# Transformer block: layer norms, QK-normalised attention, feed-forward with low-rank experts

A Trainium2 kernel in raw Bass, and a series of changes to it. Each change is traced through the code, then its result is given.

The kernel runs one instruction stream per engine in a single block, and explicit semaphores order everything across engines. Tokens are normalised, transposed through PSUM and split into high and low parts `xh` and `xl`; each product of split operands is then formed by `three`, which sums three high and low matmuls. Phase A projects queries and keys for two heads at a time into banks `4 * par + g`; the scalar engine squares each bank and the vector engine then stores it. The attention steps use banks 0 to 3 for scores, 4 and 5 for transposed probabilities, and 6 and 7 for values and outputs. The last two steps are written out by hand with `N = 4 * PAIRS - 2`, and the normalisation and feed-forward tail reuses the same eight banks.

## The inputs

The reference program's inputs, by name, type and shape:

~~~text
L0_attn_hidden_states: float32 [2, 512, 512]
L0_attn_Wq: float32 [512, 4096]
L0_attn_bq: float32 [4096]
L0_attn_Wk: float32 [512, 4096]
L0_attn_bk: float32 [4096]
L0_attn_Wv: float32 [512, 4096]
L0_attn_bv: float32 [4096]
L0_attn_Wo: float32 [4096, 512]
L0_attn_bo: float32 [512]
L0_attn_gq: float32 [4096]
L0_attn_gk: float32 [4096]
L0_ffn_W_base: float32 [512, 512]
L0_ffn_b_base: float32 [512]
L0_ffn_W_gate: float32 [8, 512]
L0_ffn_W_thr: float32 [1, 512]
L0_ffn_b_thr: float32 [1]
L0_ffn_A: float32 [8, 16, 512]
L0_ffn_B: float32 [8, 512, 16]
~~~

## The kernel

This version passes the check below. Parts that the changes do not touch are left out, as marked.

~~~python
from contextlib import ExitStack
import concourse.bass as bass
from concourse import mybir
F32 = mybir.dt.float32
F32R = mybir.dt.float32r
ALU = mybir.AluOpType
ACT = mybir.ActivationFunctionType
AX = mybir.AxisListType
P = 128
def build(nc, x, w_qk, w_v, w_o, tables, bo, w_base, w_in, b_t, b_base, b_thr, out):
    NT = x.shape[0]
    D = x.shape[2]
    C = D // P
    HEADS = w_qk.shape[0]
    INNER = HEADS * P
    PAIRS = HEADS // 2
    TB = NT // 2
    S = TB * P
    TOK = NT * P
    E = 8
    R = P // E
    IN = P + E + 1
    WIDE = 2 * P
    LN_EPS, RMS_EPS = 1e-5, 1e-6
    SCORE_SCALE = float(P) ** -0.5
    assert C == TB == 4 and S == 512
    BY_BATCH = [(par, g) for b in range(2) for par in range(2) for g in (2 * b, 2 * b + 1)]
    q_k_scratch = nc.dram_tensor("q_k_scratch", [HEADS, P, 2, TOK], F32, kind="Internal").ap()
    with ExitStack() as ctx:
        def sb(name, shape, dt=F32, stack=ctx):
            return stack.enter_context(nc.sbuf_tensor(name, shape, dt))
        def sem(name):
            return ctx.enter_context(nc.semaphore(name))
        ps = ctx.enter_context(nc.psum_tensor("ps", [P, 8, 512], F32))
        SCORE, TRANS, WORK = 0, 4, 6
        X = (0, 1, 2, 3, 2, 3, 6, 7)
        LAST_TRANS = (4, 5, 0, 1)
        Z = ((4, 5, 6, 7), (7, 2, 3, 6))
        HIDDEN = (2, 0)
        BASE = ((0, 1, 4, 5), (4, 5, 6, 7))
        HW = (6, 2)
        y = sb("y", [P, NT, D])
        xh = sb("xh", [P, C, TOK], F32R)
        xl = sb("xl", [P, C, TOK], F32R)
        ident = sb("ident", [P, P])
        ones = sb("ones", [P, P])
        tab = sb("tab", [P, 5, HEADS])
        wv_stage = sb("wv_stage", [P, C, 2 * P])
        wv_hi = sb("wv_hi", [P, 2, C, 2 * P], F32R)
        wv_lo = sb("wv_lo", [P, 2, C, 2 * P], F32R)
        wo_stage = sb("wo_stage", [P, 2, D])
# ... lines 52 to 90 left out
        def factors(b, w):
            return rms_row[:, w, b * S:(b + 1) * S]
# ... lines 93 to 181 left out
        def f32(ap):
            return ap.bitcast(F32)
        block = ctx.enter_context(nc.Block())
        @block.sync
        def _(sp):
            def load_wa(h, par):
                return sp.dma_start(wa_stage[:, par], w_qk[bass.ds(h, 1)].rearrange(
                    "a p w c n -> p (a w) c n")).then_inc(wa_loaded[par], 16)
# ... lines 190 to 201 left out
            def phase_a(i, by_batch=False, last=False):
                for par in range(2):
                    if not last:
                        sp.wait_ge(wa_lo_ready, 2 * i + par + 1)
                        load_wa(2 * i + 2 + par, par)
                    sp.wait_ge(qk_out_ready, 8 * i + (6 + 2 * par if by_batch else 4 * par + 4))
                    sp.dma_start(q_k_scratch[bass.ds(2 * i + par, 1)].rearrange("a p w n -> p (a w) n"),
                                 qk_out[:, par]).then_inc(stored[par], 16)
# ... lines 210 to 212 left out
            def load_qk(pair, s):
                src = q_k_scratch[bass.ds(2 * pair + s % 2, 1), :, :, (s // 2) * S:(s // 2 + 1) * S]
                sp.dma_start(qk_in[:, s], src.rearrange("a p w n -> p (a w) n")).then_inc(qk_loaded[s], 16)
# ... lines 216 to 255 left out
        def _(pool):
            pool.memset(ident[:, :], 0.0).then_inc(const_ready, 1)
            pool.memset(ones[:, :], 1.0).then_inc(const_ready, 1)
            pool.memset(minus_half[:, :], -0.5).then_inc(const_ready, 1)
# ... lines 260 to 263 left out
            def inverse_root(dst, src, done):
                roots[0] += 1
                pool.wait_ge(var_ready, roots[0])
                pool.tensor_tensor(dst, src, minus_half[:, 0:src.shape[1]], ALU.pow).then_inc(done, 1)
            def ln_roots(stage, t, k):
                inverse_root(rstd[:, stage, t:t + k], var_eps[:, stage, t:t + k], rstd_ready)
# ... lines 270 to 273 left out
            def phase_a(i, first=False):
                for par in range(2):
                    h = 2 * i + par
                    pool.wait_ge(acc_ready, 2 * h + 4)
                    for w in range(2):
                        pool.wait_ge(sq_ready, 5 + 2 * par + w if first else 4 * h + 3 + w)
                        pool.tensor_tensor(acc[:, w, :], acc[:, w, :], squares[:, par, w, :],
                                           ALU.add).then_inc(acc_ready, 1)
            def split_weights(hi_ready, lo_ready, count, lo, stage, hi):
                pool.wait_ge(hi_ready, count)
                pool.tensor_tensor(lo, stage, f32(hi), ALU.subtract).then_inc(lo_ready, 1)
            def split_wv(pair, slot, c):
                split_weights(wv_hi_ready, wv_lo_ready, 2 * pair + c // 2 + 1,
                              wv_lo[:, slot, c:c + 2, :], wv_stage[:, c:c + 2, :], wv_hi[:, slot, c:c + 2, :])
            def split_wo(pair, slot, h):
                split_weights(wo_hi_ready, wo_lo_ready, 2 * pair + h + 1,
                              wo_lo[:, slot, h, :], wo_stage[:, h, :], wo_hi[:, slot, h, :])
# ... lines 291 to 302 left out
            def rms_roots(b):
                cols = slice(NT * b, NT * b + NT)
                inverse_root(rms[:, cols], sq_eps[:, cols], rms_ready)
            def scale_qk(p, s):
                b = s // 2
                pool.wait_ge(qk_loaded[s], 16 * p + 16)
                pool.tensor_tensor(qk_in[:, s], qk_in[:, s], rms_row[:, :, b * S:(b + 1) * S],
                                   ALU.mult).then_inc(qk_scaled, 1)
            def low_qk(s, m):
                pool.wait_ge(qk_hi_ready, m + 1)
                pool.tensor_tensor(qk_lo[:, s % 2], qk_in[:, s], f32(qk_hi[:, s % 2]),
                                   ALU.subtract).then_inc(qk_lo_ready, 1)
            def prepare_qk(p, s, m):
                scale_qk(p, s)
                low_qk(s, m)
# ... lines 318 to 349 left out
            pool.tensor_tensor(bt_lo, bt_stage[:, :], f32(bt_hi), ALU.subtract).then_inc(ffn_lo_ready, 1)
            def add_x(b):
                for t in range(TB * b + 1, TB * b + TB, 2):
                    pool.wait_ge(y_normed, t - b)
                    pool.tensor_tensor(y[:, t, :], y[:, t, :], x_again[:, t, :], ALU.add).then_inc(x_added, 1)
            def add_ffn(t):
                pool.wait_ge(ffn_normed, t + 1)
                pool.tensor_tensor(y[:, t, :], y[:, t, :], x_again[:, t, :], ALU.add).then_inc(out_ready[0], 1)
            ln_roots(1, 0, TB)
            pool.wait_ge(x_reloaded, 16 * NT)
            add_x(0)
            ln_roots(2, 0, TB)
            ln_roots(1, TB, TB)
            add_x(1)
            ln_roots(2, TB, TB)
            ln_roots(3, 0, TB)
# ... lines 366 to 370 left out
                    add_ffn(TB)
        @block.scalar
        def _(act):
            def split_wa(par, count):
                act.wait_ge(wa_loaded[par], count)
                act.activation(wa_hi[:, par], wa_stage[:, par], ACT.Copy).then_inc(wa_hi_ready, 1)
            def norm_x(b):
                act.wait_ge(nmr_ready, b + 1)
                for t in range(TB * b, TB * b + TB, 2):
                    act.activation(y[:, t, :], y[:, t, :], ACT.Identity, bias=nmr[:, 0, t:t + 1],
                                   scale=rstd[:, 0, t:t + 1]).then_inc(x_normed[0], 1)
            def high_x(b):
                for t in range(TB * b, TB * b + TB):
                    act.wait_ge(x_turned, t + 1)
                    act.activation(xh[:, :, t * P:(t + 1) * P],
                                   ps[:, X[t], :].rearrange("p (c n) -> p c n", c=C), ACT.Copy).then_inc(xh_ready, 1)
            split_wa(0, 16)
            norm_x(0)
            high_x(0)
            split_wa(1, 16)
            act.wait_ge(tab_loaded, 16)
            norm_x(1)
            def bias_columns(h, par):
                act.activation(q_k_bias[:, par, :], tab[:, 0:2, bass.ds(h, 1)].rearrange(
                    "p w a -> p (w a)"), ACT.Copy).then_inc(bias_ready, 1)
            def square(par, g, count):
                w, b = g % 2, g // 2
                act.wait_ge(qk_product, count)
                act.activation(squares[:, par, w, b * S:(b + 1) * S], ps[:, 4 * par + g, :],
                               ACT.Square, bias=q_k_bias[:, par, w:w + 1]).then_inc(sq_ready, 1)
            bias_columns(0, 0)
            bias_columns(1, 1)
            act.wait_ge(bias_ready, 2)
            for pos, (par, g) in enumerate(BY_BATCH):
                square(par, g, pos + 1)
                if pos == 2:
                    high_x(1)
                if pos == 5:
                    split_wa(0, 32)
            def phase_a(i):
                for par in range(2):
                    split_wa(1 - par, 16 * (i + 1 + par))
                    bias_columns(2 * i + par, par)
                    act.wait_ge(bias_ready, 2 * i + par + 1)
                    act.wait_ge(acc_ready, 4 * i + 2 * par + 2)
                    for g in range(4):
                        square(par, g, 8 * i + 4 * par + g + 1)
            def split_wv(pair, slot, c):
                act.activation(wv_hi[:, slot, c:c + 2, :], wv_stage[:, c:c + 2, :],
                               ACT.Copy).then_inc(wv_hi_ready, 1)
            def split_wo(pair, slot, h):
                act.activation(wo_hi[:, slot, h, :], wo_stage[:, h, :], ACT.Copy).then_inc(wo_hi_ready, 1)
            with act.Fori(1, PAIRS - 1) as i:
                phase_a(i)
# ... lines 425 to 434 left out
            def evacuate_v(item, tile, bank):
                act.wait_ge(v_product, item)
                act.activation(vh[:, tile:tile + 2, :], ps[:, bank, :].rearrange("p (t n) -> p t n", t=2),
                               ACT.Copy).then_inc(vh_ready, 1)
            def prepare_qk(s, m):
                act.wait_ge(qk_scaled, m + 1)
                act.activation(qk_hi[:, s % 2], qk_in[:, s], ACT.Copy).then_inc(qk_hi_ready, 1)
            def spread(b, banks):
                for w in range(2):
                    act.wait_ge(rms_spread, 2 * b + w + 1)
                    act.activation(factors(b, w), ps[:, banks[w], :],
                                   ACT.Copy).then_inc(rms_row_ready, 1)
            spread(0, (4, 5))
            square(*BY_BATCH[7], 8 * PAIRS)
# ... lines 449 to 453 left out
            act.wait_ge(stored[1], 16 * PAIRS)
            def evacuate_o(s, n, bank=WORK + 1):
                act.wait_ge(o_product, n + 1)
                sl, b = s % 2, s // 2
                act.activation(oth[:, sl, b * S:(b + 1) * S], ps[:, bank, :], ACT.Identity,
                               bias=v_bias[:, sl, :]).then_inc(oth_ready, 1)
            def exponentials(n, sl, i):
                act.wait_ge(max_ready, 4 * n + i + 1)
                act.activation(prob[:, i, :], ps[:, SCORE + i, :], ACT.Exp, bias=neg_max[:, sl, i:i + 1],
                               accum_out=row_sum[:, sl, i:i + 1]).then_inc(exp_ready, 1)
            def high_pt(n, i, bank=None):
                act.wait_ge(pt_product, 4 * n + i + 1)
                act.activation(pth[:, :, i * P:(i + 1) * P],
                               ps[:, TRANS + i % 2 if bank is None else bank, :].rearrange("p (k q) -> p k q", k=TB),
                               ACT.Copy).then_inc(pth_ready, 1)
            def v_bias_column(h, sl, n):
                act.activation(v_bias[:, sl, :], tab[:, 4, bass.ds(h, 1)], ACT.Copy).then_inc(bias_ready, 1)
                act.wait_ge(bias_ready, HEADS + n + 1)
            def step(p, s, weights, first=False):
                n = 4 * p + s
                h, b, sl = 2 * p + s % 2, s // 2, s % 2
                if not first:
                    evacuate_o((s - 1) % 4, n - 1)
                for i in range(TB):
                    exponentials(n, sl, i)
                for i in range(TB):
                    high_pt(n, i)
                    if i == 1:
                        evacuate_v(n + 3, TB * (1 - b) + 2 * sl, WORK)
# ... lines 483 to 487 left out
            def wo_pair(pair, slot):
                def both():
                    act.wait_ge(wo_loaded, 16 * pair + 16)
                    split_wo(pair, slot, 0)
                    split_wo(pair, slot, 1)
                return both
            def wv_pair(pair, slot):
                def both():
                    act.wait_ge(wv_loaded, 16 * pair + 16)
                    split_wv(pair, slot, 0)
                    split_wv(pair, slot, 2)
                return both
            def wo_part(pair, slot, h):
                def one():
                    act.wait_ge(wo_loaded, 16 * pair + 16)
                    split_wo(pair, slot, h)
                return one
            def wv_part(pair, slot, c):
                def one():
                    act.wait_ge(wv_loaded, 16 * pair + 16)
                    split_wv(pair, slot, c)
                return one
            def nothing():
                pass
            step(0, 0, wo_pair(0, 0), first=True)
            step(0, 1, wv_pair(1, 1))
            def pair_steps(p, par, last=False):
                step(p, 2, wo_part(p + 1, 1 - par, 0))
                step(p, 3, wo_part(p + 1, 1 - par, 1))
                step(p + 1, 0, nothing if last else wv_part(p + 2, par, 0))
                step(p + 1, 1, nothing if last else wv_part(p + 2, par, 2))
            with act.Fori(0, (PAIRS - 2) // 2) as i:
                pair_steps(2 * i, 0)
                pair_steps(2 * i + 1, 1)
            pair_steps(PAIRS - 2, 0, last=True)
            def ffn_weights():
                act.wait_ge(ffn_loaded, 16 * 4)
                act.activation(wb_hi, wb_stage[:, :, :], ACT.Copy).then_inc(ffn_hi_ready, 1)
                act.activation(in_hi[:, :], in_stage[:, :], ACT.Copy).then_inc(ffn_hi_ready, 1)
                act.activation(bt_hi, bt_stage[:, :], ACT.Copy).then_inc(ffn_hi_ready, 1)
            def norm_y(b):
                act.wait_ge(nmr_ready, 3 + 2 * b)
                for t in range(TB * b + 1, TB * b + TB):
                    act.activation(y[:, t, :], y[:, t, :], ACT.Identity, bias=nmr[:, 1, t:t + 1],
                                   scale=rstd[:, 1, t:t + 1]).then_inc(y_normed, 1)
            def make_z(b):
                act.wait_ge(nmr_ready, 4 + 2 * b)
                for k in range(0, TB, 2):
                    t = TB * b + k
                    if b:
                        act.wait_ge(z_turned, k + 1)
                    act.activation(z[:, k, :], y[:, t, :], ACT.Identity, bias=nmr[:, 2, t:t + 1],
                                   scale=rstd[:, 2, t:t + 1]).then_inc(z_ready[0], 1)
            def high_z(b, tiles):
                for t in (TB * b + k for k in tiles):
                    act.wait_ge(z_turned, t + 1)
                    act.activation(xh[:, :, t * P:(t + 1) * P],
                                   ps[:, Z[b][t % TB], :].rearrange("p (c n) -> p c n", c=C),
                                   ACT.Copy).then_inc(zh_ready, 1)
            def gate_exps(b):
                gb = slice(TB * b, TB * b + TB)
# ... lines 549 to 552 left out
            def high_hw(b):
                act.wait_ge(hw_turned, b + 1)
                act.activation(hw_hi[:, b, :], ps[:, HW[b], :], ACT.Copy).then_inc(hw_hi_ready, 1)
            def norm_ffn(t, count):
                act.wait_ge(nmr_ready, count)
                act.activation(x_again[:, t, :], x_again[:, t, :], ACT.Identity, bias=nmr[:, 3, t:t + 1],
                               scale=rstd[:, 3, t:t + 1]).then_inc(ffn_normed, 1)
            N = 4 * PAIRS - 2
            evacuate_o(1, N - 1)
            for i in range(TB):
                exponentials(N, 0, i)
            ffn_weights()
            v_bias_column(HEADS - 2, 0, N)
            v_bias_column(HEADS - 1, 1, N + 1)
            high_pt(N, 0)
            high_pt(N, 1)
            exponentials(N + 1, 1, 0)
            exponentials(N + 1, 1, 1)
            high_pt(N, 2)
            high_pt(N, 3)
            exponentials(N + 1, 1, 2)
            exponentials(N + 1, 1, 3)
            for i in range(TB):
                high_pt(N + 1, i, LAST_TRANS[i])
            evacuate_o(2, N)
            evacuate_o(3, N + 1, bank=WORK)
            norm_y(0)
            make_z(0)
            high_z(0, range(TB))
            norm_y(1)
            gate_exps(0)
            make_z(1)
            high_hw(0)
            high_z(1, range(TB))
            for t in range(TB):
                norm_ffn(t, 7)
            gate_exps(1)
            high_hw(1)
            for t in range(TB, NT):
                norm_ffn(t, t + 4)
        @block.tensor
        def _(pe):
            def three(outp, lhs, rhs, first, last):
                pe.matmul(outp, lhs[0], rhs[0], start=first, stop=False)
                pe.matmul(outp, lhs[0], rhs[1], start=False, stop=False)
                return pe.matmul(outp, lhs[1], rhs[0], start=False, stop=last)
            pe.wait_ge(const_ready, 4)
            def turn_x(b):
                for t in range(TB * b, TB * b + TB):
                    pe.wait_ge(x_normed[t % 2], t // 2 + 1)
                    for c in range(C):
                        ins = pe.transpose(ps[:, X[t], c * P:(c + 1) * P], y[:, t, c * P:(c + 1) * P], ident[:, :])
                    ins.then_inc(x_turned, 1)
            def q_or_k(par, g):
                w, b = g % 2, g // 2
                cols = slice(b * S, (b + 1) * S)
                for c in range(C):
                    ins = three(ps[:, 4 * par + g, :], (wa_hi[:, par, w, c], wa_lo[:, par, w, c]),
                                (xh[:, c, cols], xl[:, c, cols]), c == 0, c == C - 1)
                ins.then_inc(qk_product, 1)
            turn_x(0)
            pe.wait_ge(xl_ready, TB)
            for pos, (par, g) in enumerate(BY_BATCH):
                if pos == 0 or pos == 2:
                    pe.wait_ge(wa_lo_ready, par + 1)
                if pos == 3:
                    turn_x(1)
                if pos == 4:
                    pe.wait_ge(xl_ready, NT)
                q_or_k(par, g)
            def phase_a(i):
                for par in range(2):
                    pe.wait_ge(wa_lo_ready, 2 * i + par + 1)
                    for g in range(4):
                        q_or_k(par, g)
            with pe.Fori(1, PAIRS - 1) as i:
                phase_a(i)
            def v_item(slot, tile, bank):
                for k in range(2):
                    cols = slice((tile + k) * P, (tile + k + 1) * P)
                    for c in range(C):
                        ins = three(ps[:, bank, 2 * P * k:2 * P * (k + 1)], (xh[:, c, cols], xl[:, c, cols]),
                                    (wv_hi[:, slot, c], wv_lo[:, slot, c]), c == 0, c == C - 1)
                ins.then_inc(v_product, 1)
            def column_sums(b, bank):
                for w in range(2):
                    for t in range(TB):
                        col = NT * b + TB * w + t
                        tok = slice((TB * b + t) * P, (TB * b + t + 1) * P)
                        ins = pe.matmul(ps[:, bank, col:col + 1], acc[:, w, tok], ones[:, 0:1],
                                        start=True, stop=True)
                ins.then_inc(col_sums, 1)
            def spread(b, banks):
                for w in range(2):
                    pe.wait_ge(diag_ready, 2 * b + w + 1)
                    pe.matmul(ps[:, banks[w], :], ones[:, :], factors(b, w),
                              start=True, stop=True).then_inc(rms_spread, 1)
            done = 8 * (PAIRS - 1)
            for pos, (par, g) in enumerate(BY_BATCH):
# ... lines 652 to 654 left out
                if pos == 4:
                    pe.wait_ge(acc_ready, 2 * HEADS + 4)
                    pe.wait_ge(qk_out_ready, done + 4)
                    column_sums(0, 0)
                if pos == 6:
# ... lines 660 to 662 left out
            pe.wait_ge(acc_ready, 2 * HEADS + 8)
            pe.wait_ge(qk_out_ready, done + 8)
            column_sums(1, 2)
            v_item(0, 2, WORK + 1)
# ... lines 667 to 669 left out
            def y_item(slot, tile, bank):
                cols = slice(tile * P, (tile + 1) * P)
                for h in range(2):
                    ins = three(ps[:, bank, :], (oth[:, h, cols], otl[:, h, cols]),
                                (wo_hi[:, slot, h, :], wo_lo[:, slot, h, :]), h == 0, h == 1)
                ins.then_inc(y_product, 1)
            def scores(n, sl):
                for i in range(TB):
                    rows = slice(i * P, (i + 1) * P)
                    three(ps[:, SCORE + i, :], (qk_hi[:, sl, 0, rows], qk_lo[:, sl, 0, rows]),
                          (qk_hi[:, sl, 1, :], qk_lo[:, sl, 1, :]), True, True).then_inc(scores_ready, 1)
            def turn_probs(n, i, bank=None):
                pe.wait_ge(prob_ready, 4 * n + i + 1)
                if bank is None:
                    bank = TRANS + i % 2
                    if i >= 2:
                        pe.wait_ge(ptl_ready, 4 * n + i - 1)
                for k in range(TB):
                    ins = pe.transpose(ps[:, bank, k * P:(k + 1) * P],
                                       prob[:, i, k * P:(k + 1) * P], ident[:, :])
                ins.then_inc(pt_product, 1)
            def attend(n, sl, b, bank):
                d = slice(sl * P, (sl + 1) * P)
                for half in range(2):
                    pe.wait_ge(ptl_ready, 4 * n + 2 * half + 2)
                    cols = slice(half * 2 * P, (half + 1) * 2 * P)
                    for k in range(TB):
                        ins = three(ps[:, bank, cols], (vh[:, TB * b + k, d], vl[:, TB * b + k, d]),
                                    (pth[:, k, cols], ptl[:, k, cols]), k == 0, k == TB - 1)
                ins.then_inc(o_product, 1)
            def step(p, s, par, y_items=2, first=False):
                n = 4 * p + s
# ... lines 702 to 714 left out
                for i in range(TB):
                    turn_probs(n, i)
                    if i == 1:
                        if first:
# ... lines 719 to 733 left out
            def pair_steps(p, par):
                step(p, 2, par)
                step(p, 3, par)
                step(p + 1, 0, 1 - par)
                step(p + 1, 1, 1 - par)
# ... lines 739 to 742 left out
            N = 4 * PAIRS - 2
# ... lines 744 to 747 left out
            pe.wait_ge(vl_ready, N + 2)
            pe.wait_ge(otl_ready, N)
            pe.wait_ge(wo_lo_ready, 2 * PAIRS)
            for t, bank in enumerate((WORK, WORK + 1, TRANS, TRANS + 1)):
                y_item(1, t, bank)
            for i in range(2):
                pe.wait_ge(y_added, 2 * N + 1 + i)
                turn_probs(N, i)
            pe.wait_ge(qk_lo_ready, N + 2)
            pe.wait_ge(prob_ready, 4 * N + 4)
            scores(N + 1, 1)
            turn_probs(N, 2)
            turn_probs(N, 3)
            attend(N, 0, 1, WORK + 1)
            for i in range(TB):
                turn_probs(N + 1, i, LAST_TRANS[i])
            attend(N + 1, 1, 1, WORK)
            pe.wait_ge(otl_ready, N + 2)
            for i in range(TB):
                y_item(1, TB + i, SCORE + i)
            def turn_z(b, tiles):
                for k in tiles:
                    pe.wait_ge(z_ready[k % 2], 2 * b + k // 2 + 1)
                    for c in range(C):
                        ins = pe.transpose(ps[:, Z[b][k], c * P:(c + 1) * P],
                                           z[:, k, c * P:(c + 1) * P], ident[:, :])
                    ins.then_inc(z_turned, 1)
            def hidden(b):
                for k in range(TB):
                    t = TB * b + k
                    pe.wait_ge(zl_ready, t + 1)
                    cols = slice(t * P, (t + 1) * P)
                    half = slice(WIDE * (k % 2), WIDE * (k % 2 + 1))
                    for c in range(C):
                        rhs = slice(c * IN, c * IN + WIDE)
                        ins = three(ps[:, HIDDEN[b] + k // 2, half], (xh[:, c, cols], xl[:, c, cols]),
                                    (in_hi[:, rhs], in_lo[:, rhs]), c == 0, c == C - 1)
                ins.then_inc(hidden_ready, 1)
            def base(b, k):
                cols = slice((TB * b + k) * P, (TB * b + k + 1) * P)
                for c in range(C):
                    three(ps[:, BASE[b][k], :], (xh[:, c, cols], xl[:, c, cols]),
                          (wb_hi[:, c, :], wb_lo[:, c, :]), c == 0, False)
            def turn_hw(b):
                pe.wait_ge(hw_ready, b + 1)
                for k in range(TB):
                    ins = pe.transpose(ps[:, HW[b], k * P:(k + 1) * P], hw[:, b, k * P:(k + 1) * P], ident[:, :])
                ins.then_inc(hw_turned, 1)
            def experts(b, k):
                pe.wait_ge(hw_lo_ready, b + 1)
                cols = slice(k * P, (k + 1) * P)
                three(ps[:, BASE[b][k], :], (hw_hi[:, b, cols], hw_lo[:, b, cols]), (bt_hi, bt_lo),
                      False, True).then_inc(ffn_product, 1)
            turn_z(0, range(TB))
# ... lines 802 to 822 left out
        def _(dve):
            links, measured, roots = [0], [0], [0]
            def link(ins):
                links[0] += 1
                ins.then_inc(chain, 1)
                dve.wait_ge(chain, links[0])
            def tile_stats(src, stage, t):
                dve.bn_stats(stats[:, stage, t, :], src[:, t, :]).then_inc(stats_ready, 1)
            def tile_moments(stage, t):
                measured[0] += 1
                dve.wait_ge(stats_ready, measured[0])
                dve.bn_aggr(mv[:, stage, t, :], stats[:, stage, t, :]).then_inc(mv_ready, 1)
            def moments(src, stage, tiles, before=None):
                for j, t in enumerate(tiles):
                    if before:
                        before(t)
                    tile_stats(src, stage, t)
                    if j:
                        tile_moments(stage, tiles[j - 1])
                tile_moments(stage, tiles[-1])
            def variances(stage, t, k):
                tiles = slice(t, t + k)
                dve.wait_ge(mv_ready, measured[0])
                dve.tensor_scalar(var_eps[:, stage, tiles], mv[:, stage, tiles, 1], LN_EPS, None,
                                  ALU.add).then_inc(var_ready, 1)
            def wait_roots():
                roots[0] += 1
                dve.wait_ge(rstd_ready, roots[0])
            def offsets(stage, t, k):
                tiles = slice(t, t + k)
                wait_roots()
                dve.scalar_tensor_tensor(out=nmr[:, stage, tiles], in0=mv[:, stage, tiles, 0], scalar=-1.0,
                                         in1=rstd[:, stage, tiles], op0=ALU.mult,
                                         op1=ALU.mult).then_inc(nmr_ready, 1)
            def low_wa(par):
                dve.tensor_tensor(wa_lo[:, par], wa_stage[:, par], f32(wa_hi[:, par]),
                                  ALU.subtract).then_inc(wa_lo_ready, 1)
            def norm_x(b):
                moments(y, 0, range(TB * b, TB * b + TB), before=lambda t: dve.wait_ge(x_loaded[t], 16))
                variances(0, TB * b, TB)
                offsets(0, TB * b, TB)
                for t in range(TB * b + 1, TB * b + TB, 2):
                    dve.tensor_scalar(y[:, t, :], y[:, t, :], mv[:, 0, t, 0:1], rstd[:, 0, t:t + 1],
                                      ALU.subtract, ALU.mult).then_inc(x_normed[1], 1)
            def low_x(b):
                for t in range(TB * b, TB * b + TB):
                    dve.wait_ge(xh_ready, t + 1)
                    cols = slice(t * P, (t + 1) * P)
                    dve.tensor_tensor(xl[:, :, cols], ps[:, X[t], :].rearrange("p (c n) -> p c n", c=C),
                                      f32(xh[:, :, cols]), ALU.subtract).then_inc(xl_ready, 1)
            norm_x(0)
            dve.wait_ge(wa_hi_ready, 1)
            low_wa(0)
            low_x(0)
            dve.wait_ge(wa_hi_ready, 2)
            low_wa(1)
            norm_x(1)
            dve.wait_ge(tab_loaded, 16)
            def store_qk(par, g, h, count):
                w, b = g % 2, g // 2
                dve.wait_ge(sq_ready, count)
                dve.tensor_scalar(qk_out[:, par, w, b * S:(b + 1) * S], ps[:, 4 * par + g, :],
                                  tab[:, w, bass.ds(h, 1)], tab[:, 2 + w, bass.ds(h, 1)],
                                  ALU.add, ALU.mult).then_inc(qk_out_ready, 1)
            for pos, (par, g) in enumerate(BY_BATCH):
                store_qk(par, g, par, pos + 1)
                if pos == 2:
                    low_x(1)
                if pos == 5:
                    dve.wait_ge(wa_hi_ready, 3)
                    low_wa(0)
            def phase_a(i):
                for par in range(2):
                    h = 2 * i + par
                    dve.wait_ge(wa_hi_ready, h + 2)
                    low_wa(1 - par)
                    dve.wait_ge(stored[par], 16 * i)
                    for g in range(4):
                        store_qk(par, g, h, 4 * h + g + 1)
            with dve.Fori(1, PAIRS - 1) as i:
                phase_a(i)
            def mean_squares(b, bank):
                cols = slice(NT * b, NT * b + NT)
                dve.wait_ge(col_sums, b + 1)
                dve.tensor_scalar(sq_eps[:, cols], ps[:, bank, cols], 1.0 / INNER, RMS_EPS,
                                  ALU.mult, ALU.add).then_inc(var_ready, 1)
            def diagonals(b):
                dve.wait_ge(rms_ready, b + 1)
                for w in range(2):
                    for k in range(TB):
                        col = NT * b + TB * w + k
                        ins = dve.tensor_scalar(factors(b, w)[:, k * P:(k + 1) * P], ident[:, :],
                                                rms[:, col:col + 1], 1.0 if w else SCORE_SCALE,
                                                ALU.mult, ALU.mult)
                    ins.then_inc(diag_ready, 1)
            dve.wait_ge(wa_hi_ready, HEADS)
            low_wa(1)
# ... lines 920 to 926 left out
            def split_v(item, tile, bank):
                dve.wait_ge(vh_ready, item)
                dve.tensor_tensor(vl[:, tile:tile + 2, :], ps[:, bank, :].rearrange("p (t n) -> p t n", t=2),
                                  f32(vh[:, tile:tile + 2, :]), ALU.subtract).then_inc(vl_ready, 1)
# ... lines 931 to 936 left out
            def add_y(count, tile, bank):
                dve.wait_ge(y_product, count)
                return dve.tensor_tensor(y[:, tile, :], y[:, tile, :], ps[:, bank, :], ALU.add)
            def evacuate_o(h, s, n, bank=WORK + 1):
                sl, b = s % 2, s // 2
                cols = slice(b * S, (b + 1) * S)
                dve.wait_ge(oth_ready, n + 1)
                dve.scalar_tensor_tensor(out=otl[:, sl, cols], in0=ps[:, bank, :],
                                         scalar=tab[:, 4, bass.ds(h, 1)], in1=f32(oth[:, sl, cols]),
                                         op0=ALU.add, op1=ALU.subtract).then_inc(otl_ready, 1)
            def maximum(n, sl, i):
                dve.wait_ge(scores_ready, 4 * n + i + 1)
                dve.tensor_reduce(neg_max[:, sl, i:i + 1], ps[:, SCORE + i, :], AX.X, ALU.max,
                                  negate=True).then_inc(max_ready, 1)
            def normalize(n, sl, i):
                dve.wait_ge(exp_ready, 4 * n + i + 1)
                dve.reciprocal(row_inv[:, sl, i:i + 1], row_sum[:, sl, i:i + 1]).then_inc(inv_ready, 1)
                dve.wait_ge(inv_ready, 4 * n + i + 1)
                dve.tensor_scalar(prob[:, i, :], prob[:, i, :], row_inv[:, sl, i:i + 1], None,
                                  ALU.mult).then_inc(prob_ready, 1)
            def low_pt(n, i, bank=None):
                dve.wait_ge(pth_ready, 4 * n + i + 1)
                rows = slice(i * P, (i + 1) * P)
                dve.tensor_tensor(ptl[:, :, rows],
                                  ps[:, TRANS + i % 2 if bank is None else bank, :].rearrange(
                                      "p (k q) -> p k q", k=TB),
                                  f32(pth[:, :, rows]), ALU.subtract).then_inc(ptl_ready, 1)
# ... lines 964 to 980 left out
            def pair_steps(p):
                step(p, 2)
                step(p, 3)
                step(p + 1, 0)
                step(p + 1, 1)
# ... lines 986 to 988 left out
            pair_steps(PAIRS - 2)
            def add_x(t):
                if t % 2:
                    dve.wait_ge(x_added, t // 2 + 1)
# ... lines 993 to 1000 left out
            def make_z(b):
                for k in range(1, TB, 2):
                    t = TB * b + k
                    if b:
                        dve.wait_ge(z_turned, k + 1)
                    dve.tensor_scalar(z[:, k, :], y[:, t, :], mv[:, 2, t, 0:1], rstd[:, 2, t:t + 1],
                                      ALU.subtract, ALU.mult).then_inc(z_ready[1], 1)
            def low_z(k, b):
# ... lines 1009 to 1011 left out
                dve.tensor_tensor(xl[:, :, cols], ps[:, Z[b][k], :].rearrange("p (c n) -> p c n", c=C),
                                  f32(xh[:, :, cols]), ALU.subtract).then_inc(zl_ready, 1)
            def both(b):
                return ps[:, HIDDEN[b]:HIDDEN[b] + 2, :].rearrange("p j (i n) -> p (j i) n", n=WIDE)
            def over_experts(b, k):
                return g_s[:, k, TB * b:TB * b + TB].unsqueeze(2).broadcast_to([P, TB, E])
# ... lines 1018 to 1045 left out
            def low_hw(b):
                dve.wait_ge(hw_hi_ready, b + 1)
                dve.tensor_tensor(hw_lo[:, b, :], ps[:, HW[b], :], f32(hw_hi[:, b, :]),
                                  ALU.subtract).then_inc(hw_lo_ready, 1)
            def add_bias(t):
                dve.wait_ge(ffn_product, t + 1)
                return dve.tensor_tensor(x_again[:, t, :], ps[:, BASE[t // TB][t % TB], :], bb, ALU.add)
            def add_ffn(t):
                dve.wait_ge(ffn_normed, t + 1)
                dve.tensor_tensor(y[:, t, :], y[:, t, :], x_again[:, t, :], ALU.add).then_inc(out_ready[1], 1)
            N = 4 * PAIRS - 2
            added = 2 * N - 4
            maximum(N, 0, 0)
            maximum(N, 0, 1)
            evacuate_o(HEADS - 1, 1, N - 1)
            maximum(N, 0, 2)
            maximum(N, 0, 3)
# ... lines 1063 to 1066 left out
                add_y(added + tile + 1, tile, bank).then_inc(y_added, 1)
            normalize(N, 0, 2)
            normalize(N, 0, 3)
            for tile, bank in last_y[2:4]:
                add_y(added + tile + 1, tile, bank).then_inc(y_added, 1)
            dve.wait_ge(y_added, 2 * N + 2)
            tile_stats(y, 1, 0)
            low_pt(N, 0)
            low_pt(N, 1)
            for i in range(TB):
                maximum(N + 1, 1, i)
            low_pt(N, 2)
            low_pt(N, 3)
            for i in range(TB):
                normalize(N + 1, 1, i)
                if i == 1:
                    tile_stats(y, 1, 1)
            for i in range(TB):
                low_pt(N + 1, i, LAST_TRANS[i])
            tile_stats(y, 1, 2)
            tile_stats(y, 1, 3)
            for t in range(TB):
                tile_moments(1, t)
            variances(1, 0, TB)
            evacuate_o(HEADS - 2, 2, N)
            evacuate_o(HEADS - 1, 3, N + 1, bank=WORK)
            offsets(1, 0, TB)
            moments(y, 2, (0, 2, 1, 3), before=add_x)
            variances(2, 0, TB)
            for t in range(TB, TB + 2):
                add_y(added + t + 1, t, SCORE + t - TB).then_inc(y_added, 1)
            offsets(2, 0, TB)
            make_z(0)
            for t in range(TB + 2, NT):
                add_y(added + t + 1, t, SCORE + t - TB).then_inc(y_added, 1)
            dve.wait_ge(y_added, 2 * N + 2 + TB)
            moments(y, 1, range(TB, NT), before=lambda t: low_z(t - TB, 0))
            variances(1, TB, TB)
            offsets(1, TB, TB)
            gate_arguments(0)
            moments(y, 2, (TB, TB + 2, TB + 1, TB + 3), before=add_x)
            variances(2, TB, TB)
            gates(0)
            offsets(2, TB, TB)
            make_z(1)
            low_hw(0)
# ... lines 1113 to 1118 left out
            dve.wait_ge(ffn_read, TB)
            moments(x_again, 3, range(TB))
            variances(3, 0, TB)
            offsets(3, 0, TB)
            gate_arguments(1)
            gates(1)
# ... lines 1125 to 1127 left out
            for t in range(TB, NT):
                link(add_bias(t))
                moments(x_again, 3, (t,))
                variances(3, t, 1)
                if t > TB:
                    offsets(3, t - 1, 1)
                if t == TB + 2:
                    add_ffn(t - 1)
            offsets(3, NT - 1, 1)
            add_ffn(NT - 2)
            add_ffn(NT - 1)
def kernel(L0_attn_hidden_states, L0_attn_Wq, L0_attn_bq, L0_attn_Wk, L0_attn_bk, L0_attn_Wv, L0_attn_bv,
# ... lines 1140 to 1145 left out
    D, C = x.shape[-1], x.shape[-1] // P
    inner = L0_attn_Wq.shape[1]
    heads = inner // P
    def by_head(w, n):
        return np.asarray(w).reshape(C, P, inner // n, n).transpose(2, 1, 0, 3)
    def chunks(w):
        return np.asarray(w).reshape(C, P, -1).transpose(1, 0, 2)
    def columns(v):
        return np.asarray(v).reshape(heads, P).T
    def on_all(v):
        return np.broadcast_to(np.asarray(v), (P, v.shape[0]))
# ... lines 1157 to 1176 left out
    aps = [nc.dram_tensor(name, a.shape, mybir.dt.from_np(a.dtype), kind="ExternalInput").ap()
           for name, a in arrays.items()]
    out = nc.dram_tensor("out", arrays["x"].shape, F32, kind="ExternalOutput").ap()
# ... lines 1180 to 1183 left out
~~~

## The check

Each version is built for the chip and then run in the instruction-level simulator with its race detector on. The run must end, and the outputs must be finite and agree with the reference within bounds. A version can fail by a data race (a PSUM bank conflict among them), a semaphore race, a deadlock, NaN or inf, wrong values, a read of memory that it has not written, or a refusal by the build. The simulator fills memory that was never written with NaN and refuses most reads of bytes that still belong to an earlier tile.

## Change 1, to the kernel above

~~~diff
--- before.py
+++ after.py
@@ -33,7 +33,6 @@
             return ctx.enter_context(nc.semaphore(name))
         ps = ctx.enter_context(nc.psum_tensor("ps", [P, 8, 512], F32))
         SCORE, TRANS, WORK = 0, 4, 6
-        X = (0, 1, 2, 3, 2, 3, 6, 7)
         LAST_TRANS = (4, 5, 0, 1)
         Z = ((4, 5, 6, 7), (7, 2, 3, 6))
         HIDDEN = (2, 0)
@@ -383,9 +382,9 @@
                 for t in range(TB * b, TB * b + TB):
                     act.wait_ge(x_turned, t + 1)
                     act.activation(xh[:, :, t * P:(t + 1) * P],
-                                   ps[:, X[t], :].rearrange("p (c n) -> p c n", c=C), ACT.Copy).then_inc(xh_ready, 1)
+                                   ps[:, t, :].rearrange("p (c n) -> p c n", c=C), ACT.Copy).then_inc(xh_ready, 1)
+            norm_x(0)
             split_wa(0, 16)
-            norm_x(0)
             high_x(0)
             split_wa(1, 16)
             act.wait_ge(tab_loaded, 16)
@@ -403,7 +402,7 @@
             act.wait_ge(bias_ready, 2)
             for pos, (par, g) in enumerate(BY_BATCH):
                 square(par, g, pos + 1)
-                if pos == 2:
+                if pos == 3:
                     high_x(1)
                 if pos == 5:
                     split_wa(0, 32)
@@ -601,7 +600,7 @@
                 for t in range(TB * b, TB * b + TB):
                     pe.wait_ge(x_normed[t % 2], t // 2 + 1)
                     for c in range(C):
-                        ins = pe.transpose(ps[:, X[t], c * P:(c + 1) * P], y[:, t, c * P:(c + 1) * P], ident[:, :])
+                        ins = pe.transpose(ps[:, t, c * P:(c + 1) * P], y[:, t, c * P:(c + 1) * P], ident[:, :])
                     ins.then_inc(x_turned, 1)
             def q_or_k(par, g):
                 w, b = g % 2, g // 2
@@ -615,9 +614,9 @@
             for pos, (par, g) in enumerate(BY_BATCH):
                 if pos == 0 or pos == 2:
                     pe.wait_ge(wa_lo_ready, par + 1)
-                if pos == 3:
+                if pos == 4:
+                    pe.wait_ge(qk_out_ready, 4)
                     turn_x(1)
-                if pos == 4:
                     pe.wait_ge(xl_ready, NT)
                 q_or_k(par, g)
             def phase_a(i):
@@ -868,7 +867,7 @@
                 for t in range(TB * b, TB * b + TB):
                     dve.wait_ge(xh_ready, t + 1)
                     cols = slice(t * P, (t + 1) * P)
-                    dve.tensor_tensor(xl[:, :, cols], ps[:, X[t], :].rearrange("p (c n) -> p c n", c=C),
+                    dve.tensor_tensor(xl[:, :, cols], ps[:, t, :].rearrange("p (c n) -> p c n", c=C),
                                       f32(xh[:, :, cols]), ALU.subtract).then_inc(xl_ready, 1)
             norm_x(0)
             dve.wait_ge(wa_hi_ready, 1)
@@ -886,7 +885,7 @@
                                   ALU.add, ALU.mult).then_inc(qk_out_ready, 1)
             for pos, (par, g) in enumerate(BY_BATCH):
                 store_qk(par, g, par, pos + 1)
-                if pos == 2:
+                if pos == 3:
                     low_x(1)
                 if pos == 5:
                     dve.wait_ge(wa_hi_ready, 3)
~~~

The change drops the table `X`, moves each x tile's transpose to PSUM bank `t`, shifts `turn_x(1)`, `high_x(1)` and `low_x(1)` later, and puts `norm_x(0)` before `split_wa(0, 16)`. Two things are to be checked: whether `qk_out_ready` at 4 covers every read of banks 4 and 5 before `turn_x(1)` overwrites them, and whether the shifted waits on the three engines form no cycle.

`q_or_k` at positions 2 and 3 writes banks 4 and 5. Each bank is read by `square`, then by `store_qk`, which waits for `sq_ready` at `pos + 1`. Each store increments `qk_out_ready` once, and a fifth store needs a product that the tensor engine computes only after this wait. A count of 4 therefore means that four stores, and the four squares ahead of them, are complete. Both readers of banks 4 and 5 have finished.

The new order starts with four products, which feed squares 1 to 4 and stores 1 to 4. `qk_out_ready` at 4 releases `turn_x(1)`, whose `x_normed` counts come from `norm_x(1)`, ahead of both loops. `x_turned` 5 to 8 feeds `high_x(1)`, `xh_ready` 5 to 8 feeds `low_x(1)`, and `xl_ready` at 8 releases position 4. No link needs a later one.

`low_x` reads bank `t` only after `high_x` has. Banks 6 and 7 receive products only after `xl_ready` reaches `NT`. The vector engine's `norm_x(0)` precedes `dve.wait_ge(wa_hi_ready, 1)`, so the swap with `split_wa(0, 16)` blocks nothing.

Verdict: it passes the check.

Result: the version passed the check.

## Change 2, on top of change 1

~~~diff
--- before.py
+++ after.py
@@ -1078,19 +1078,20 @@
             low_pt(N, 3)
             for i in range(TB):
                 normalize(N + 1, 1, i)
-                if i == 1:
-                    tile_stats(y, 1, 1)
-            for i in range(TB):
-                low_pt(N + 1, i, LAST_TRANS[i])
-            tile_stats(y, 1, 2)
+                if i % 2:
+                    tile_stats(y, 1, 1 + i // 2)
+            low_pt(N + 1, 0)
+            low_pt(N + 1, 1)
             tile_stats(y, 1, 3)
             for t in range(TB):
                 tile_moments(1, t)
             variances(1, 0, TB)
             evacuate_o(HEADS - 2, 2, N)
+            low_pt(N + 1, 2)
+            low_pt(N + 1, 3)
+            offsets(1, 0, TB)
             evacuate_o(HEADS - 1, 3, N + 1, bank=WORK)
-            offsets(1, 0, TB)
-            moments(y, 2, (0, 2, 1, 3), before=add_x)
+            moments(y, 2, range(TB), before=add_x)
             variances(2, 0, TB)
             for t in range(TB, TB + 2):
                 add_y(added + t + 1, t, SCORE + t - TB).then_inc(y_added, 1)
~~~

The change reorders the vector engine's tail around the last `low_pt` calls, which take default banks, and runs stage-2 `moments` in tile order. Two things are to be checked: whether `evacuate_o(HEADS - 2, 2, N)` can get its `oth_ready` count before `low_pt(N + 1, 2)` runs, and whether `low_pt(N + 1, 2)` and `low_pt(N + 1, 3)` read the banks `turn_probs` wrote.

`evacuate_o(HEADS - 2, 2, N)` waits for `oth_ready` at `N + 1`, which the scalar engine's `evacuate_o(2, N)` supplies after four `high_pt(N + 1, i, LAST_TRANS[i])` calls. Those wait for `pt_product`, and `turn_probs` with an explicit bank waits only for `prob_ready`, complete after the four `normalize` calls. `o_product` at `N + 1` comes from `attend(N, 0, 1, WORK + 1)`, earlier on the tensor engine. None of this needs `low_pt(N + 1, 2)`, so the wait is met.

`turn_probs` and `high_pt` use banks 4, 5, 0, 1. `low_pt(N + 1, 2)` and `low_pt(N + 1, 3)` now use `TRANS + i % 2`, which is 4 and 5. Those banks still hold the transposed probabilities of query tiles 0 and 1, and all their accesses are already ordered, so no race arises.

For tile 2, `ptl` becomes the tile 0 probabilities minus the tile 2 `pth`. In `attend`, `three` sums `vh` times `pth + ptl` and `vl` times `pth`. The dominant `vh` term therefore uses tile 0's weights for tile 2, and tile 1's for tile 3. The last head's output is wrong for the second half of batch 1.

Verdict: it gives wrong values.

Result: the version gave wrong values.

~~~text
output 0 (2, 512, 512): relative error 4.006e-02 (under 2e-2 is asked for); farthest at (1, 491, 292): 1.4453206062316895 for 0.6863714456558228
~~~

## Change 3, to the kernel above

~~~diff
--- before.py
+++ after.py
@@ -383,9 +383,9 @@
                 for t in range(TB * b, TB * b + TB):
                     act.wait_ge(x_turned, t + 1)
                     act.activation(xh[:, :, t * P:(t + 1) * P],
-                                   ps[:, X[t], :].rearrange("p (c n) -> p c n", c=C), ACT.Copy).then_inc(xh_ready, 1)
+                                   ps[:, t, :].rearrange("p (c n) -> p c n", c=C), ACT.Copy).then_inc(xh_ready, 1)
+            norm_x(0)
             split_wa(0, 16)
-            norm_x(0)
             high_x(0)
             split_wa(1, 16)
             act.wait_ge(tab_loaded, 16)
~~~

The change makes the scalar engine's `high_x` read PSUM bank `t` instead of `X[t]` and puts `norm_x(0)` before `split_wa(0, 16)`. Two things are to be checked: whether `high_x(1)` reads, for each of tiles 4 to 7, the bank that `turn_x(1)` wrote and `low_x(1)` reads, and whether `nmr_ready` can reach 1 without the `wa_hi_ready` increment that now follows it.

`turn_x(1)` writes banks `X[t]`, which are 2, 3, 6, 7 for tiles 4 to 7, and `low_x(1)` reads those. `high_x(1)` now reads 4, 5, 6, 7. For tile 4 it reads bank 4, which holds the product of `(1, 0)` from position 2.

After `square` at position 2 raises `sq_ready` to 3, the vector engine may start `store_qk(1, 0, 1, 3)`, which reads bank 4. The scalar engine goes straight to `high_x(1)` and waits only for `x_turned` at 5. The tensor engine raises that from `turn_x(1)` at `pos == 3`, with no wait on `qk_out_ready`. Both engines read bank 4 with nothing between them, and the Trainium skill's page "PSUM — Partial Sum Buffer" counts read against read as a collision. Tile 5 has a further fault: its read of bank 5 is unordered with `q_or_k(1, 1)` writing there. Tile 4 comes first in the loop.

On the swap, the vector engine's `norm_x(0)`, which ends `nmr_ready` at 1, stands before `dve.wait_ge(wa_hi_ready, 1)`. `offsets` there waits for `rstd_ready`, raised after `var_ready`. The count needs no `wa_hi_ready`, so only the bank choice decides.

Verdict: it fails with a data race.

Result: the version failed with a data race.

~~~text
PsumBankConflict: PSUM bank conflict (core 0): DVE READ(ps) and the earlier Activation READ(ps) both use PSUM bank 4, partitions 0-31, and nothing orders them: the earlier instruction is Activation instruction #16 and engine DVE is only synchronized with Activation instructions through #15. Two engines may not access one 2048-byte PSUM bank within the same 32-partition quadrant at the same time, reads included and whether or not their bytes overlap (here partitions 0-127 on Activation and 0-127 on DVE): the bank is one single-ported RAM per partition and the hardware does not arbitrate. On trn2 the NEFF runs to completion and NRT reports TRAINIUM_NC_ERROR_TYPE_PSUM_COLLISION (NRT_EXEC_COMPLETED_WITH_ERR, code 1004), a colliding read can return corrupted data and a colliding Activation or DVE write is mostly dropped; measured for every pairing of a PE write, an Activation read or write and a DVE read or write in one block, clean across quadrants and across banks. Order the two with a semaphore wait, or put them on different banks. (neuron-cc's scheduler fences such pairs, in a pass concourse does not run; Tile serializes the accesses to each PSUM bank.)
[cut]
~~~
